# A change to a kernel

A Trainium2 kernel in raw Bass. Each change is traced through the code before it is run; then its result is given, and at the end why.

## The inputs

The reference program's inputs, by name, type and shape:

~~~text
x: float32 [32, 128, 128]
cond_1024: float32 [32, 128]
L0_cond_Wx: float32 [128, 128]
L0_cond_Wh: float32 [128, 128]
L0_cond_b: float32 [128]
L1_cond_w_q: float32 [128, 128]
L1_cond_b_q: float32 [128]
L1_cond_w_k: float32 [128, 128]
L1_cond_b_k: float32 [128]
L1_cond_w_v: float32 [128, 128]
L1_cond_b_v: float32 [128]
L1_cond_w_o: float32 [128, 128]
L1_cond_b_o: float32 [128]
L1_cond_w_f1: float32 [128, 512]
L1_cond_b_f1: float32 [512]
L1_cond_w_f2: float32 [512, 128]
L1_cond_b_f2: float32 [128]
L1_cond_w_ada: float32 [128, 768]
L1_cond_b_ada: float32 [768]
~~~

## The kernel

This version passes the check below. Parts that the changes do not touch are left out, as marked.

~~~python
import math
import numpy as np
import concourse.bass as bass
from concourse import mybir
from contextlib import ExitStack
F32 = mybir.dt.float32
F16 = mybir.dt.float16
I32 = mybir.dt.int32
ALU = mybir.AluOpType
ACT = mybir.ActivationFunctionType
AX = mybir.AxisListType
N, T, D = 32, 128, 128
H, HD = 16, 8
FF = 512
P = 128
TS = P // N
TILES = 4
STEPS = TS * TILES
GROUPS = T // STEPS
GW = TILES * D
PAIRW = 2 * TILES
NT = GROUPS * TILES
NH3 = 3 * H
VW = HD + 1
BATCHES = 4
CHUNKS = FF // P
ROWG = 4
EPS = 1e-7
EPS2 = EPS * EPS
MAXT = float(np.float32(1.0 - 1e-5))
CLIP = math.atanh(MAXT)
LN_EPS = 1e-6
RSQRT_C = 0.375 ** 0.2
RSQRT_A, RSQRT_B = -1.25 / RSQRT_C ** 3, 1.875 / RSQRT_C
RSQRT_BITS = 1594948992.0
def _beta(a, b):
    return math.exp(math.lgamma(a) + math.lgamma(b) - math.lgamma(a + b))
BETA_UP = _beta(HD / 2, 0.5) / _beta(D / 2, 0.5)
SCALE = 1.0 / math.sqrt(HD)
def nn(value):
    return max(value, 0) if isinstance(value, int) else value
class Chain:
    def __init__(self, eng, sem):
        self.eng, self.sem, self.base, self.n, self.per = eng, sem, 0, 0, None
    def start(self, step, per=None, behind=0):
        if per is None and isinstance(step, int) and step == 0:
            return
        if self.per is None:
            self.per = per or self.n
        self.base, self.n = self.per * step, behind
    def add(self, ins):
        self.n += 1
        ins.then_inc(self.sem, 1)
    def sync(self):
        self.eng.wait_ge(self.sem, self.base + self.n)
    def link(self, ins):
        self.add(ins)
        self.sync()
def by_pairs(eng, step):
    for u in range(2):
        step(u, u)
    with eng.Fori(1, GROUPS // 2) as i:
        for u in range(2):
            step(2 * i + u, u)
def by_batches(eng, step, peeled):
    for i in range(peeled):
        for u in range(BATCHES):
            step(i, u)
    with eng.Fori(peeled, N // BATCHES - 1) as i:
        for u in range(BATCHES):
            step(i, u)
    for u in range(BATCHES):
        step(N // BATCHES - 1, u)
def uses(i, u):
    return 2 * i + u // 2 + 1
def build(nc, x, cond, Wx, Wh, b, w_q, b_q, w_k, b_k, w_v, b_v, w_o, b_o, w_f1, b_f1, w_f2, b_f2, w_ada, b_ada, out):
    v_dram = nc.dram_tensor("v_scratch", (N, T, H * VW), F32, kind="Internal").ap()
    o_dram = nc.dram_tensor("o_scratch", (N, T, D), F32, kind="Internal").ap()
    ctx = ExitStack()
    with ctx:
        def sb(name, shape, dt=F32):
            return ctx.enter_context(nc.sbuf_tensor(name, shape, dt))
        def sem(name):
            return ctx.enter_context(nc.semaphore(name))
        def tiles(ap):
            return ap.rearrange("p (k d) -> p k d", k=TILES)
# ... lines 87 to 96 left out
        ident = sb("ident", [P, P])
# ... lines 98 to 104 left out
        X1 = sb("X1", [P, GROUPS * GW])
        X2 = sb("X2", [P, GROUPS * GW])
        XN = [sb(f"XN{i}", [P, NT]) for i in range(2)]
        QK = sb("QK", [P, N, 8, T], F16)
        U1 = X2
        S = sb("S", [P, 20, NT])
        SI = sb("SI", [P, 2, NT], I32)
        MV = sb("MV", [P, NT, 2])
        LA, LB = sb("LA", [P, NT]), sb("LB", [P, NT])
        USS, RU = sb("USS", [P, NT]), sb("RU", [P, NT])
        R3 = sb("R3", [P, 3, NT])
        AL, BE = sb("AL", [P, NT]), sb("BE", [P, NT])
        x_st = [sb(f"x_st{i}", [P, TILES, D]) for i in range(2)]
# ... lines 118 to 124 left out
        SQU = [sb(f"SQU{i}", [P, TILES, D]) for i in range(2)]
        UP = [sb(f"UP{i}", [P, TILES, D]) for i in range(2)]
        uT = [sb(f"uT{i}", [P, GW]) for i in range(2)]
        Tq = [sb(f"Tq{i}", [P, 3, TILES, D]) for i in range(2)]
        SQT = sb("SQT", [P, 3, TILES, D])
        NH = TILES * NH3
        HS = sb("HS", [P, NH + TILES * 3])
        HR = sb("HR", [P, NH + TILES * 3])
        QK12 = [[sb(f"QK12{i}", [P, TILES * H, 4, HD], F16)[:, :, :, :] for i in range(2)]]
        Vaug = sb("Vaug", [P, TILES, H, VW])
        QD = [Tq[i][:, :, :, :].rearrange("p a k d -> p (a k d)").bitcast(F16)[:, 0:4 * ROWG * T]
# ... lines 136 to 146 left out
        def place(width):
            taken[0] += width
            return free[:, taken[0] - width:taken[0]]
        GA = place(GROUPS * GW)
# ... lines 151 to 153 left out
        PA = [tiles(place(GW)) for _ in range(2)]
# ... lines 155 to 158 left out
        RV = sb("RV", [P, 6, TILES])
        ps = ctx.enter_context(nc.psum_tensor("ps", [P, 8, 512], F32))
        rnn_w = sem("rnn_w")
        all_w = sem("all_w")
        x_in = [sem(f"x_in{i}") for i in range(2)]
        x_copied = sem("x_copied")
# ... lines 165 to 174 left out
        h_ready = sem("h_ready")
        rnn_mm = sem("rnn_mm")
# ... lines 177 to 254 left out
        tmp2_ready = sem("tmp2_ready")
        y_done = sem("y_done")
        chain_bn = sem("chain_bn")
        chain_small = sem("chain_small")
        chain_ln = sem("chain_ln")
        chain_centre = sem("chain_centre")
        chain_clip = sem("chain_clip")
        chain_front = sem("chain_front")
        chain_heads = sem("chain_heads")
        chain_pool = sem("chain_pool")
        chain_bn3 = sem("chain_bn3")
        chain_small3 = sem("chain_small3")
        chain_rv = sem("chain_rv")
        x1x2_done = sem("x1x2_done")
        v_in, o_out = ([sem(f"{n}{i}") for i in range(2)] for n in ("v_in", "o_out"))
        o_in = [sem(f"o_in{i}") for i in range(2)]
        y_out = sem("y_out")
        hr_sqrt, low_done = sem("hr_sqrt"), sem("low_done")
        block = ctx.enter_context(nc.Block())
        def dram_pair(ap, i, s):
            v = ap.rearrange("n (i k s) d -> s n i k d", i=GROUPS // 2, s=TS)
            return v[s, :, bass.ds(i, 1), :, :].rearrange("n o k d -> n (o k) d")
        def pair_rows(store, i, s):
            return store[s * N:(s + 1) * N, bass.ds(i * 2 * GW, 2 * GW)].rearrange("n (k d) -> n k d", d=D)
        dram_tile = lambda ap, j, s: ap.rearrange("n (g k s) d -> s n g k d", g=GROUPS, s=TS)[s, :, bass.ds(j, 1), :, :].rearrange("n o k d -> n (o k) d")
        def d_places(j, k):
            src = ps[:, 6 + k % 2, :].bitcast(F16).rearrange("p (g s n) -> p g s n", g=8, s=TS)
            return QK[:, :, :, bass.ds(STEPS * j + TS * k, TS)].rearrange("p n g s -> p g s n"), src
        def rows4(ap, width=D):
            return ap.unsqueeze(1).broadcast_to([P, TILES, width])
        def cols(store, j, width):
            return store[:, bass.ds(j * width, width)]
        def per_tile(numbers, j):
            return cols(numbers, j, TILES).unsqueeze(2).broadcast_to([P, TILES, D])
        def heads(par, i):
            return Tq[par][:, i, :, :].rearrange("p k (h d) -> p (k h) d", d=HD)
        @block.sync
        def _(sp):
            def load_x(j, par):
                for s in range(TS):
                    sp.dma_start(tiles(cols(X1, j, GW))[s * N:(s + 1) * N, :, :], dram_tile(x, j, s)).then_inc(x_in[par], 16)
            load_x(0, 0)
            sp.dma_start(wx_sb[:, :], Wx).then_inc(rnn_w, 16)
# ... lines 298 to 310 left out
            sp.dma_start(w2_sb[:, :, :], w_f2.rearrange("(c p) d -> p c d", p=P)).then_inc(all_w, 16)
            with sp.Fori(1, GROUPS // 2) as i:
                for u in range(2):
                    sp.wait_ge(x_in[u], 64 * i)
                    load_x(2 * i + u, u)
            def store_v(j, par):
                sp.wait_ge(v_ready, j + 1)
                for s in range(TS):
                    sp.dma_start(dram_tile(v_dram, j, s),
                                 Vaug[s * N:(s + 1) * N, :, :, :].rearrange("n k h c -> n k (h c)")).then_inc(v_out, 16)
            by_pairs(sp, store_v)
            sp.wait_ge(v_out, 64 * GROUPS)
            def load_v(n, par):
                sp.dma_start(Vb[par][:, 0:H * VW], v_dram[bass.ds(n, 1), :, :].rearrange("o t c -> (o t) c")).then_inc(v_in[par], 16)
            def store_o(n, par):
                sp.wait_ge(o_norm, n + 1)
                sp.dma_start(o_dram[bass.ds(n, 1), :, :].rearrange("o t d -> (o t) d"), ob[par][:, :]).then_inc(o_out[par], 16)
            for n in range(2):
                load_v(n, n)
            def batch(i, u):
                n, par = BATCHES * i + u, u % 2
                if not (isinstance(n, int) and (n == 0 or n == N - 1)):
                    sp.wait_ge(pv_ps, n)
                    load_v(n + 1, 1 - par)
                if not (isinstance(n, int) and n < 3):
                    store_o(n - 3, 1 - par)
            by_batches(sp, batch, 1)
            for n in range(N - 3, N):
                store_o(n, n % 2)
            for par in range(2):
                sp.wait_ge(o_out[par], 16 * (N // 2))
            def load_o(i, par):
                sp.wait_ge(oT_ps, nn(2 * i - 2))
                for s in range(TS):
                    sp.dma_start(o_ld[par][s * N:(s + 1) * N, :].rearrange("n (k d) -> n k d", d=D), dram_pair(o_dram, i, s)).then_inc(o_in[par], 16)
            for i in range(GROUPS // 2):
                load_o(i, i % 2)
            def store_y(i):
                sp.wait_ge(y_done, 2 * i + 2)
                for s in range(TS):
                    sp.dma_start(dram_pair(out, i, s), pair_rows(X2, i, s)).then_inc(y_out, 16)
            with sp.Fori(0, GROUPS // 2) as i:
                store_y(i)
            sp.wait_ge(y_out, 16 * TS * (GROUPS // 2))
        @block.gpsimd
        def _(pool):
            G = nc.gpsimd
            G.memset(ident[:, :], 0.0).then_inc(pool_chain, 1)
            G.memset(ones_row[:, :], 1.0).then_inc(pool_const, 1)
            G.memset(Vaug[:, :, :, :], 1.0).then_inc(pool_const, 1)
            G.memset(ones[:, :], 1.0).then_inc(pool_chain, 1)
            for i in range(2):
                G.memset(Vb[i][:, :], 0.0).then_inc(pool_const, 1)
            pool.wait_ge(pool_chain, 2)
            G.affine_select(out=ident[:, :], in_=ident[:, :], compare_op=ALU.not_equal, fill=1.0, base=0,
                            pattern=[[-1, P]], channel_multiplier=1).then_inc(pool_chain, 1)
            pool.wait_ge(pool_chain, 3)
            G.tensor_copy(ident16[:, :], ident[:, :]).then_inc(pool_const, 1)
            def copy_x(j, par, loads):
                pool.wait_ge(x_in[par], 64 * loads)
                pool.wait_ge(xT_ps, nn(j - 1))
                G.tensor_tensor(x_st[par][:, :, :], tiles(cols(X1, j, GW)), ones[:, :].unsqueeze(2).broadcast_to([P, TILES, D]),
                                ALU.mult).then_inc(x_copied, 1)
            for j in range(4):
                copy_x(j, j % 2, j // 2 + 1)
            pool.wait_ge(setup_done, 1)
            def modulate(j, par, centred, value):
                pool.wait_ge(centred, value)
                chain1.start(j)
                chain1.link(G.tensor_tensor(U0[par][:, :, :], U0[par][:, :, :], rows4(ada[:, D:2 * D]), ALU.mult))
                G.tensor_tensor(tiles(cols(U1, j, GW)), U0[par][:, :, :], rows4(ada[:, 0:D]), ALU.add).then_inc(u_stored, 1)
            chain1 = Chain(pool, chain_pool)
            def square(j, par):
                pool.wait_ge(u_stored, j + 1)
                pool.wait_ge(uss_done, nn(j - 1))
                G.tensor_tensor(SQU[par][:, :, :], tiles(cols(U1, j, GW)), tiles(cols(U1, j, GW)), ALU.mult).then_inc(squ_done, 1)
            def centre(j, par):
                pool.wait_ge(u_stored, nn(j - 1))
                centre1.start(j)
                centre1.link(G.tensor_tensor(U0[par][:, :, :], tiles(cols(X1, j, GW)), per_tile(LA, j), ALU.mult))
                G.tensor_tensor(U0[par][:, :, :], U0[par][:, :, :], per_tile(LB, j), ALU.subtract).then_inc(u0_done, 1)
            centre1 = Chain(pool, chain_centre)
            def pair(i):
                for u in range(2):
                    copy_x(2 * i + 4 + u, u, i + 3)
                pool.wait_ge(ln_ready, i + 1)
                for u in range(2):
                    centre(2 * i + u, u)
                    modulate(2 * i + u, u, u0_done, 2 * i + u + 1)
                    square(2 * i + u, u)
# ... lines 401 to 407 left out
            def clip_u(j, par, pair):
                pool.wait_ge(ru_ready, pair + 1)
                pool.wait_ge(uT_ps, nn(j - 1))
                G.tensor_tensor(UP[par][:, :, :], tiles(cols(U1, j, GW)), per_tile(RU, j), ALU.mult).then_inc(up_ready, 1)
            def scale_k(j, par):
                pool.wait_ge(hr_ready, j + 1)
                f = HS[:, TILES * H:2 * TILES * H].unsqueeze(2).broadcast_to([P, TILES * H, HD])
                G.tensor_tensor(heads(par, 1), heads(par, 1), f, ALU.mult).then_inc(fk_ready, 1)
            def scale_v(j, par):
                pool.wait_ge(hr_ready, j + 1)
                pool.wait_ge(v_out, 64 * j)
                f = HS[:, 2 * TILES * H:NH].unsqueeze(2).broadcast_to([P, TILES * H, HD])
                G.tensor_tensor(Vaug[:, :, :, 0:HD].rearrange("p k h d -> p (k h) d"), heads(par, 2), f, ALU.mult).then_inc(v_ready, 1)
            def low_parts(j, par, which=(0, 1)):
                for i in which:
                    pool.wait_ge(q1_done, 2 * j + i + 1)
                    if i:
                        pool.wait_ge(fk_ready, j + 1)
                    G.tensor_tensor(QK12[par][i][:, :, 1 + i, :], heads(par, i), QK12[par][i][:, :, 0, :], ALU.subtract).then_inc(low_done, 1)
            def project(j, par, pair=None, which=(0, 1)):
                scale_k(j, par)
                scale_v(j, par)
                if pair is not None:
                    clip_u(j + 2, par, pair)
                low_parts(j, par, which)
# ... lines 433 to 437 left out
            project(1, 1, 1)
            with pool.Fori(1, GROUPS // 2 - 1) as i:
                for u in range(2):
                    project(2 * i + u, u, i + 1)
            project(GROUPS - 2, 0)
            project(GROUPS - 1, 1, which=(0,))
            def gated(j, par):
                pool.wait_ge(p_done, j + 1)
                G.tensor_tensor(tiles(cols(GA, j, GW)), PA[par][:, :, :], rows4(ada[:, 2 * D:3 * D]), ALU.mult).then_inc(ga_ready, 1)
                pool.wait_ge(ga_ready, j + 1)
                pool.wait_ge(r3_done, nn(j - 1))
                G.tensor_tensor(SQ3[par][:, 2, :, :], tiles(cols(GA, j, GW)), tiles(cols(X1, j, GW)), ALU.mult).then_inc(xg_ready, 1)
            by_pairs(pool, gated)
            pool.wait_ge(ab_ready, 1)
            def update(j, done):
                G.tensor_tensor(tiles(cols(GA, j, GW)), tiles(cols(GA, j, GW)), per_tile(BE, j), ALU.mult).then_inc(done, 1)
            by_pairs(pool, lambda j, par: update(j, tmp_ready))
            def modulate3(j, par):
                pool.wait_ge(u0_done3, j + 1)
                G.tensor_tensor(tiles(cols(U3, j, GW)), tiles(cols(U3, j, GW)), rows4(ada[:, 4 * D:5 * D]), ALU.mult).then_inc(um_done3, 1)
            by_pairs(pool, modulate3)
            def gated2(j, par):
                pool.wait_ge(p2_done, j + 1)
                G.tensor_tensor(tiles(cols(GA, j, GW)), PA[par][:, :, :], rows4(ada[:, 5 * D:6 * D]), ALU.mult).then_inc(ga2_ready, 1)
                pool.wait_ge(ga2_ready, j + 1)
                pool.wait_ge(r32_done, nn(j - 1))
                G.tensor_tensor(SQ3[par][:, 2, :, :], tiles(cols(GA, j, GW)), tiles(cols(X2, j, GW)), ALU.mult).then_inc(xg2_ready, 1)
            def clip_u3(j, par):
                pool.wait_ge(uT_ps3, nn(j - 1))
                G.tensor_tensor(UP[par][:, :, :], tiles(cols(U3, j, GW)), per_tile(RU, j), ALU.mult).then_inc(up_ready3, 1)
            def hidden(j, par):
                clip_u3(j + 2, par)
                if not (isinstance(j, int) and j == 0):
                    gated2(j - 1, 1 - par)
            pool.wait_ge(ru_ready3, 1)
# ... lines 473 to 475 left out
            hidden(1, 1)
            with pool.Fori(1, GROUPS // 2 - 1) as i:
                for u in range(2):
                    hidden(2 * i + u, u)
# ... lines 480 to 484 left out
        def _(act):
            A = nc.scalar
            def group(i, par):
                for s in range(STEPS):
                    act.wait_ge(rnn_mm, STEPS * i + s + 1)
                    A.activation(hsT[:, s * N:(s + 1) * N], ps[:, par, s * N:(s + 1) * N], ACT.Tanh).then_inc(h_ready, 1)
            by_pairs(act, group)
            def square_u(j, par, store, stored, summed, squared):
                act.wait_ge(stored, j + 1)
                act.wait_ge(summed, nn(j - 1))
                A.activation(SQU[par][:, :, :], tiles(cols(store, j, GW)), ACT.Square).then_inc(squared, 1)
            def copy_uT(j, par, bank, done, readers, count, copied):
                act.wait_ge(done, j + 1)
                act.wait_ge(readers, nn(count))
                A.activation(uT[par][:, :], ps[:, bank, :], ACT.Copy).then_inc(copied, 1)
            def copy_d(j, k):
                act.wait_ge(d_ps, TILES * j + k + 1)
                A.activation(*d_places(j, k), ACT.Copy).then_inc(d_copied, 1)
# ... lines 503 to 540 left out
            def exps(n, par):
                for hf in range(2):
                    act.wait_ge(s_ps, 2 * n + hf + 1)
                    act.wait_ge(pv_ps, nn(n - 1))
                    A.activation(Pb[par][:, 2 * hf:2 * hf + 2, :, :].rearrange("p j g q -> p (j g q)"),
                                 ps[:, 2 * hf:2 * hf + 2, :].rearrange("p j c -> p (j c)"),
                                 ACT.Exp, scale=SCALE).then_inc(p_ready, 1)
# ... lines 548 to 552 left out
            def squares(j, par, p_sem, sqp, ga_sem, sqg, summed):
                act.wait_ge(p_sem, j + 1)
                act.wait_ge(summed, nn(j - 1))
                A.activation(SQ3[par][:, 0, :, :], PA[par][:, :, :], ACT.Square).then_inc(sqp, 1)
                act.wait_ge(ga_sem, j + 1)
                A.activation(SQ3[par][:, 1, :, :], tiles(cols(GA, j, GW)), ACT.Square).then_inc(sqg, 1)
            def after_attention(j, par):
                act.wait_ge(oT_ps, j + 1)
                act.wait_ge(wo_ps, nn(j - 1))
                A.activation(oT[par][:, :], ps[:, 3 * par, :], ACT.Copy).then_inc(oT_copied, 1)
                if not (isinstance(j, int) and j == 0):
                    squares(j - 1, 1 - par, p_done, sqp_ready, ga_ready, sqg_ready, r3_done)
            by_pairs(act, after_attention)
            squares(GROUPS - 1, 1, p_done, sqp_ready, ga_ready, sqg_ready, r3_done)
            def tanh(n):
                act.wait_ge(na_ready, n)
                A.activation(S[:, 5, :], S[:, 4, :], ACT.Tanh).then_inc(th_ready, 1)
            tanh(1)
            def scaled(j, dst, src, numbers, done):
                for k in range(TILES):
                    at = bass.ds(j * GW + k * D, D)
                    ins = A.activation(dst[:, at], src[:, at], ACT.Copy, scale=numbers[:, bass.ds(TILES * j + k, 1)])
                ins.then_inc(done, 1)
            act.wait_ge(ab_ready, 1)
            by_pairs(act, lambda j, par: scaled(j, X2, X1, AL, ax_ready))
            act.wait_ge(ln_ready3, 1)
            by_pairs(act, lambda j, par: scaled(j, U3, X2, LA, xs_done3))
            by_pairs(act, lambda j, par: square_u(j, par, U3, u_stored3, uss_done3, squ_done3))
            def copy_vT(j, par, c):
                act.wait_ge(f1_ps, CHUNKS * j + c + 1)
                act.wait_ge(f2_ps, nn(TILES * (j - 1)))
                act.wait_ge(vsq_done, nn(CHUNKS * (j - 1)))
                A.activation(vT[par][:, c * GW:(c + 1) * GW], ps[:, 1 + c, :], ACT.Identity, bias=b1[:, c:c + 1]).then_inc(vT_copied, 1)
            def square_v(j, par, c):
                act.wait_ge(vT_copied, CHUNKS * j + c + 1)
                act.wait_ge(ss_ps, nn(j - 1))
                A.activation(vsq[par][:, c * GW:(c + 1) * GW], vT[par][:, c * GW:(c + 1) * GW], ACT.Square).then_inc(vsq_done, 1)
            def root_v(j):
                act.wait_ge(rv_max, j + 1)
                A.activation(RV[:, 1, :], RV[:, 0, :], ACT.Sqrt).then_inc(rv_sqrt, 1)
            def hidden(j, par, last=0):
                for c in range(CHUNKS):
                    square_v(j, par, c)
                    if last < 2:
                        copy_vT(j + 1, 1 - par, c)
                    if c == 0 and not (isinstance(j, int) and j == 0):
                        root_v(j - 1)
                if not last:
                    copy_uT(j + 2, par, 0, uT_ps3, f1_ps, CHUNKS * (j + 1), uT_copied3)
                if not (isinstance(j, int) and j == 0):
                    squares(j - 1, 1 - par, p2_done, sqp2_ready, ga2_ready, sqg2_ready, r32_done)
            copy_uT(0, 0, 0, uT_ps3, f1_ps, 0, uT_copied3)
# ... lines 605 to 608 left out
            hidden(1, 1)
            with act.Fori(1, GROUPS // 2 - 1) as i:
                for u in range(2):
                    hidden(2 * i + u, u)
# ... lines 613 to 617 left out
            act.wait_ge(ab2_ready, 1)
            by_pairs(act, lambda j, par: scaled(j, X2, X2, AL, ax2_ready))
        @block.vector
        def _(dve):
            V = nc.vector
# ... lines 623 to 627 left out
            V.tensor_copy(h0T[:, :], ps[:, 2, 0:N]).then_inc(h_ready, 1)
            V.tensor_copy(cond4[:, :, :], ps[:, 2, 0:N].unsqueeze(1).broadcast_to([P, TS, N])).then_inc(cond_ready, 1)
            def copy_xT(j):
                dve.wait_ge(xT_ps, j + 1)
                dve.wait_ge(xw_ready, j)
                V.tensor_copy(xT_sb[:, :], ps[:, 4, :]).then_inc(xT_copied, 1)
            def add_ada():
                all_rows = {0: 5, 1: 6}
                dve.wait_ge(all_w, (13 + CHUNKS) * 16)
                for half, bank in all_rows.items():
                    c = 3 * D * half
                    dve.wait_ge(ada_ps, half + 1)
                    V.tensor_tensor(ada[:, c:c + 3 * D], ada[:, c:c + 3 * D], ps[:, bank, 0:3 * D], ALU.add).then_inc(ada_used, 1)
                dve.wait_ge(ada_used, 2)
                for c in (D, 4 * D):
                    V.tensor_scalar_add(ada[:, c:c + D], ada[:, c:c + D], 1.0).then_inc(ada_used, 1)
                dve.wait_ge(ada_used, 4)
                V.memset(carry[:, :], 0.0).then_inc(setup_done, 1)
            def statistics(store, j, par, chain):
                for k in range(TILES):
                    chain.add(V.bn_stats(st[par][:, k, :], store[:, bass.ds(j * GW + k * D, D)]))
            def combine(par, chain):
                chain.sync()
                V.memset(carry[:, 1:2], 0.0)
                for k in range(TILES):
                    chain.add(V.bn_aggr(mv[:, k, :], st[par][:, k, :]))
            def keep(j, chain):
                chain.link(V.tensor_copy(MV[:, bass.ds(TILES * j, TILES), :], mv[:, :, :]))
            def states(j, par):
                bn.start(j)
                dve.wait_ge(hT_ready, j + 1)
                dve.wait_ge(x_copied, j + 1)
                V.tensor_tensor(tiles(cols(X1, j, GW)), tiles(cols(X1, j, GW)), tiles(ps[:, 2 + par, :]), ALU.add).then_inc(x1_added, 1)
                dve.wait_ge(x1_added, j + 1)
                V.memset(carry[:, 0:1], 0.0)
                statistics(X1, j, 0, bn)
                combine(0, bn)
                bn.sync()
                keep(j, bn)
            bn = Chain(dve, chain_bn)
            def rsqrt(dst, src, xh, w, chain):
                chain.add(V.tensor_scalar(xh, src, -0.5, None, ALU.mult))
                chain.link(V.tensor_scalar(dst.bitcast(I32), src.bitcast(I32), -0.5, RSQRT_BITS, ALU.mult, ALU.add))
                chain.link(V.tensor_tensor(w, dst, dst, ALU.mult))
                chain.link(V.tensor_tensor(w, w, src, ALU.mult))
                chain.link(V.scalar_tensor_tensor(w, w, RSQRT_A, w, ALU.add, ALU.mult))
                chain.link(V.scalar_tensor_tensor(dst, w, RSQRT_B, dst, ALU.add, ALU.mult))
                chain.link(V.tensor_tensor(w, dst, dst, ALU.mult))
                chain.link(V.tensor_tensor(w, w, xh, ALU.mult))
                chain.link(V.scalar_tensor_tensor(dst, w, 1.5, dst, ALU.add, ALU.mult))
            def ln_coefficients(at, w, xn, chain, ready):
                link, add = chain.link, chain.add
                mean, var = MV[:, at, 0], MV[:, at, 1]
                def row(i):
                    return S[:, i, 0:w]
                link(V.tensor_tensor(row(6), mean, mean, ALU.mult))
                link(V.tensor_tensor(row(7), row(6), var, ALU.add))
# ... lines 685 to 708 left out
                link(V.tensor_scalar(row(6), w2, 1.0 / 15, None, ALU.mult))
                src, to = 6, 7
                for k in (13, 11, 9, 7, 5, 3):
                    link(V.scalar_tensor_tensor(row(to), row(src), 1.0 / k, w2, ALU.add, ALU.mult))
                    src, to = to, src
                link(V.scalar_tensor_tensor(row(to), row(src), 1.0, z_or_m, ALU.add, ALU.mult))
                src, to = to, src
                link(V.scalar_tensor_tensor(row(to), row(13), 0.5 * math.log(2.0), row(src), ALU.mult, ALU.add))
                link(V.tensor_tensor(row(12), row(to), row(9), ALU.mult))
                link(V.tensor_tensor(row(6), row(12), row(12), ALU.mult))
# ... lines 719 to 723 left out
            def sum_u(j, par, squared, summed):
                dve.wait_ge(squared, j + 1)
                V.reduce_sum(cols(USS, j, TILES), SQU[par][:, :, :], AX.X).then_inc(summed, 1)
            def clip_factors(at, w, chain, ready):
                row = lambda i: S[:, i, 0:w]
                chain.link(V.tensor_scalar(row(16), USS[:, at], EPS2, None, ALU.max))
                rsqrt(row(17), row(16), row(18), row(19), chain)
                V.tensor_scalar(RU[:, at], row(17), CLIP, 1.0, ALU.mult, ALU.min).then_inc(ready, 1)
            def row(i):
                return S[:, i, :]
            ln1, clip1, front1 = Chain(dve, chain_ln), Chain(dve, chain_clip), Chain(dve, chain_front)
            def clip_pair(i):
                for u in range(2):
                    sum_u(2 * i + u, u, squ_done, uss_done)
                clip1.start(i)
                dve.wait_ge(uss_done, 2 * i + 2)
                clip_factors(bass.ds(PAIRW * i, PAIRW), PAIRW, clip1, ru_ready)
            def pair(i, last=False, next_xT=True):
                states(2 * i + 1, 1)
                if not last:
                    copy_xT(2 * i + 3)
                ln1.start(i)
                ln_coefficients(bass.ds(PAIRW * i, PAIRW), PAIRW, XN[0], ln1, ln_ready)
                if not last:
                    if next_xT:
                        copy_xT(2 * i + 4)
                    states(2 * i + 2, 0)
                if not (isinstance(i, int) and i == 0):
                    if last:
                        front_pair()
                    clip_pair(i - 1)
            def front_pair():
                dve.wait_ge(ln_ready, GROUPS // 2)
                for par in range(2):
                    at = (GROUPS - 2 + par)
                    dve.wait_ge(u_stored, GROUPS - 3 + par)
                    front1.link(V.tensor_tensor(U0[par][:, :, :], tiles(cols(X1, at, GW)), per_tile(LA, at), ALU.mult))
                    V.tensor_tensor(U0[par][:, :, :], U0[par][:, :, :], per_tile(LB, at), ALU.subtract).then_inc(u0_last, 1)
            copy_xT(0)
# ... lines 763 to 771 left out
            def repeat_parts(j, par):
                dve.wait_ge(low_done, 2 * j + 2)
                q, k = QK12[par]
                V.tensor_copy(q[:, :, 2:4, :].rearrange("p h b d -> p h (b d)"), q[:, :, 0:2, :].rearrange("p h b d -> p h (b d)"))
                V.tensor_copy(k[:, :, 1, :], k[:, :, 0, :])
                V.tensor_copy(k[:, :, 3, :], k[:, :, 2, :]).then_inc(q2_done, 1)
# ... lines 778 to 824 left out
            def mask_q(n, par):
                q = QK[:, bass.ds(n, 1), 0:4, :].rearrange("p o j t -> p (o j) t")
                dve.wait_ge(s_ps, nn(2 * n - 2))
                for g in range(ROWG):
                    ins = V.tensor_scalar(QD[par][:, :, g, :], q, mask[:, g:g + 1], None, ALU.mult)
                ins.then_inc(qd_ready, 1)
            def evacuate(n, par):
                dve.wait_ge(pv_ps, n + 1)
                V.tensor_copy(OTs[par][:, :, :], ps[:, 4 + 3 * par, :].rearrange("p (j q) -> p j q", j=4)).then_inc(ot_copied, 1)
            def normal(n, par, sent):
                dve.wait_ge(o4_ps, n + 1)
                o4 = ps[:, 5 + par, :].rearrange("p (h c) -> p h c", c=32)
                V.reciprocal(rec[par][:, :], o4[:, :, HD]).then_inc(rec_done, 1)
                dve.wait_ge(rec_done, n + 1)
                dve.wait_ge(o_out[par], 16 * sent)
                V.scalar_tensor_tensor(ob[par][:, :].rearrange("p (h d) -> p h d", d=HD), o4[:, :, 0:HD], 1.0 / BETA_UP,
                                       rec[par][:, :].unsqueeze(2).broadcast_to([P, H, HD]), ALU.mult, ALU.mult).then_inc(o_norm, 1)
# ... lines 842 to 845 left out
            def batch(i, u):
                n, par = BATCHES * i + u, u % 2
                first, last = (isinstance(i, int) and i == k for k in (0, N // BATCHES - 1))
                if not (last and u >= 2):
                    mask_q(n + 2, par)
                if not (first and u < 1):
                    evacuate(n - 1, 1 - par)
                if not (first and u < 2):
                    normal(n - 2, par, uses(i, u - 2) - 1)
# ... lines 855 to 858 left out
            def sum3(j, par, sqp, sqg, xg, done):
                dve.wait_ge(sqp, j + 1)
                dve.wait_ge(sqg, j + 1)
                dve.wait_ge(xg, j + 1)
                V.reduce_sum(R3[:, :, bass.ds(TILES * j, TILES)], SQ3[par][:, :, :, :], AX.X).then_inc(done, 1)
            def mobius(xn, n, ready):
                link, add = small.link, small.add
# ... lines 866 to 895 left out
            def after_attention(j, par):
                dve.wait_ge(wo_ps, j + 1)
                V.tensor_tensor(PA[par][:, :, :], tiles(ps[:, 1 + par, :]), rows4(bo[:, :]), ALU.add).then_inc(p_done, 1)
                if not (isinstance(j, int) and j == 0):
                    sum3(j - 1, 1 - par, sqp_ready, sqg_ready, xg_ready, r3_done)
            by_pairs(dve, after_attention)
# ... lines 902 to 905 left out
            def new_x(j, par):
                lag = not (isinstance(j, int) and j == 0)
                if lag:
                    bn3.start(j - 1, per=2 * TILES + 1, behind=TILES)
                    combine(1 - par, bn3)
                dve.wait_ge(ax_ready, j + 1)
                dve.wait_ge(tmp_ready, j + 1)
                V.tensor_tensor(cols(X2, j, GW), cols(X2, j, GW), cols(GA, j, GW), ALU.add).then_inc(x2_done, 1)
                if lag:
                    bn3.sync()
                    keep(j - 1, bn3)
                dve.wait_ge(x2_done, j + 1)
                V.memset(carry[:, 0:1], 0.0)
                statistics(X2, j, par, bn3)
            by_pairs(dve, new_x)
            combine(1, bn3)
            bn3.sync()
            keep(GROUPS - 1, bn3)
            ln_coefficients(bass.ds(0, NT), NT, XN[1], small, ln_ready3)
            dve.wait_ge(ln_ready3, 1)
            def centre(j):
                dve.wait_ge(xs_done3, j + 1)
                V.tensor_tensor(tiles(cols(U3, j, GW)), tiles(cols(U3, j, GW)), per_tile(LB, j), ALU.subtract).then_inc(u0_done3, 1)
            def shift(j):
                dve.wait_ge(um_done3, j + 1)
                V.tensor_tensor(tiles(cols(U3, j, GW)), tiles(cols(U3, j, GW)), rows4(ada[:, 3 * D:4 * D]), ALU.add).then_inc(u_stored3, 1)
            def normalise(j, par):
                centre(j)
                if not (isinstance(j, int) and j == 0):
                    shift(j - 1)
            by_pairs(dve, normalise)
            shift(GROUPS - 1)
            by_pairs(dve, lambda j, par: sum_u(j, par, squ_done3, uss_done3))
            dve.wait_ge(uss_done3, GROUPS)
            clip_factors(bass.ds(0, NT), NT, small, ru_ready3)
            def add_chunks(j, par, hf):
                dve.wait_ge(vsq_done, CHUNKS * j + 2 * hf + 2)
                at = [vsq[par][:, c * GW:(c + 1) * GW] for c in range(CHUNKS)]
                V.tensor_tensor(at[2 * hf], at[2 * hf], at[2 * hf + 1], ALU.add).then_inc(sum_half, 1)
                if hf:
                    dve.wait_ge(sum_half, 2 * j + 2)
                    V.tensor_tensor(at[0], at[0], at[2], ALU.add).then_inc(sum_done, 1)
            rvc = Chain(dve, chain_rv)
            def clip_v(j):
                dve.wait_ge(rv_sqrt, j)
                dve.wait_ge(ss_ps, j + 1)
                V.tensor_scalar(RV[:, 0, :], ps[:, 5, 0:TILES], EPS2, None, ALU.max).then_inc(rv_max, 1)
            def second(j, par):
                rvc.start(j)
                dve.wait_ge(rv_sqrt, j + 1)
                rvc.link(V.tensor_scalar(RV[:, 2, :], RV[:, 1, :], 1.0 / CLIP, 1.0, ALU.mult, ALU.max))
                rvc.link(V.reciprocal(RV[:, 4, :], RV[:, 2, :]))
                dve.wait_ge(f2_ps, TILES * (j + 1))
                for k in range(TILES):
                    ins = V.scalar_tensor_tensor(PA[par][:, k, :], ps[:, 6 + par, k * D:(k + 1) * D], RV[:, 4, k:k + 1], b2[:, :],
                                                 ALU.mult, ALU.add)
                ins.then_inc(p2_done, 1)
            def sum2(j, par):
                sum3(j, par, sqp2_ready, sqg2_ready, xg2_ready, r32_done)
            def hidden(j, par):
                lag, lag2 = (not (isinstance(j, int) and j < n) for n in (1, 2))
                if lag:
                    clip_v(j - 1)
                add_chunks(j, par, 0)
                if lag:
                    second(j - 1, 1 - par)
                add_chunks(j, par, 1)
                if lag2:
                    sum2(j - 2, par)
# ... lines 975 to 981 left out
            def add_x1(j):
                dve.wait_ge(ax2_ready, j + 1)
                V.tensor_tensor(cols(X2, j, GW), cols(X2, j, GW), cols(X1, j, GW), ALU.add).then_inc(x1x2_done, 1)
            def add_update(j):
                dve.wait_ge(tmp2_ready, j + 1)
                dve.wait_ge(x1x2_done, j + 1)
                V.tensor_tensor(cols(X2, j, GW), cols(X2, j, GW), cols(GA, j, GW), ALU.add).then_inc(y_done, 1)
            def final(j, par):
                add_x1(j)
                if not (isinstance(j, int) and j == 0):
                    add_update(j - 1)
            by_pairs(dve, final)
            add_update(GROUPS - 1)
        @block.tensor
        def _(pe):
            mm = nc.tensor.matmul
            turn = nc.tensor.transpose
            def x_transpose(j, par, k):
                if k == 0:
                    pe.wait_ge(x_copied, j + 1)
                    pe.wait_ge(xT_copied, j)
                ins = turn(ps[:, 4, k * P:(k + 1) * P], x_st[par][:, k, :], ident[:, :])
                if k == TILES - 1:
                    ins.then_inc(xT_ps, 1)
            def x_transposes(j, par):
                for k in range(TILES):
                    x_transpose(j, par, k)
            def x_product(j, par, k):
                if k == 0:
                    pe.wait_ge(xT_copied, j + 1)
                ins = mm(ps[:, par, k * P:(k + 1) * P], wx_sb[:, :], xT_sb[:, k * P:(k + 1) * P], start=False, stop=False, skip_group_check=True)
                if k == TILES - 1:
                    ins.then_inc(xw_ready, 1)
            def bias(par, k):
                mm(ps[:, par, k * P:(k + 1) * P], b_row[:, :], ones_row[:, :], start=k == 0, stop=False, skip_group_check=True)
            def rnn_step(i, s, par):
                pe.wait_ge(h_ready, STEPS * i + s + 1)
                rhs = hsT[:, (s - 1) * N:s * N] if s else (hsT[:, (STEPS - 1) * N:] if not (isinstance(i, int) and i == 0) else h0T[:, :])
                for c in range(0, D, 32):
                    ins = mm(ps[c:c + 32, par, s * N:(s + 1) * N], wh_sb[:, c:c + 32], rhs, start=False, stop=s == STEPS - 1,
                             skip_group_check=True)
                ins.then_inc(rnn_mm, 1)
            def h_transpose(i, par, k):
                if k == 0:
                    pe.wait_ge(x1_added, nn(i - 1))
                ins = turn(ps[:, 2 + par, k * P:(k + 1) * P], hsT[:, k * P:(k + 1) * P], ident[:, :])
                if k == TILES - 1:
                    ins.then_inc(hT_ready, 1)
            pe.wait_ge(pool_const, 5)
            pe.wait_ge(pool_chain, 3)
            pe.wait_ge(rnn_w, 64)
            turn(ps[:, 2, 0:N], cond_sb[:, :], ident[0:N, 0:N]).then_inc(condT_ps, 1)
            x_transposes(0, 0)
            for k in range(TILES):
                bias(0, k)
            for k in range(TILES):
                x_product(0, 0, k)
            def ada_piece(n):
                if n == 0:
                    pe.wait_ge(all_w, (13 + CHUNKS) * 16)
                    pe.wait_ge(cond_ready, 1)
                ins = mm(ps[:, 5 + n // 3, (n % 3) * D:(n % 3 + 1) * D], cond4[:, :, :].rearrange("p s n -> p (s n)"),
                         wada_sb[:, n * D:(n + 1) * D], start=True, stop=True)
                if n % 3 == 2:
                    ins.then_inc(ada_ps, 1)
            def group(i, par, last=False):
                ada_at = {0: {9: 0, 11: 1}, 1: {4: 2, 8: 3, 10: 4, 13: 5}}.get(i, {}) if isinstance(i, int) else {}
                x_at, bias_at, product_at = {1: 0, 2: 1, 3: 2, 5: 3}, {6: 0, 7: 1, 9: 2, 10: 3}, {11: 0, 13: 1, 14: 2, 15: 3}
                first = isinstance(i, int) and i == 0
                for s in range(STEPS):
                    rnn_step(i, s, par)
                    if s == 0 and not first:
                        h_transpose(i - 1, 1 - par, TILES - 1)
                    if s % TS == 0 and s:
                        h_transpose(i, par, s // TS - 1)
                    if s in x_at and not last:
                        x_transpose(i + 1, 1 - par, x_at[s])
                    if s in bias_at and not last:
                        bias(1 - par, bias_at[s])
                    if s in product_at and not last:
                        x_product(i + 1, 1 - par, product_at[s])
                    if s in ada_at:
                        ada_piece(ada_at[s])
            group(0, 0)
            group(1, 1)
            with pe.Fori(1, GROUPS // 2 - 1) as i:
                for u in range(2):
                    group(2 * i + u, u)
            group(GROUPS - 2, 0)
            group(GROUPS - 1, 1, last=True)
            pe.wait_ge(h_ready, STEPS * GROUPS + 1)
            h_transpose(GROUPS - 1, 1, TILES - 1)
            def u_transposes(j, par, bank, ready, copied, copies, done):
                pe.wait_ge(ready, j + 1)
                pe.wait_ge(copied, nn(copies))
                for k in range(TILES):
                    ins = turn(ps[:, bank, k * P:(k + 1) * P], UP[par][:, k, :], ident[:, :])
                ins.then_inc(done, 1)
            def split_transposes(j, k, parity, copied=None, count=None):
                if k == 0:
                    pe.wait_ge(q2_done, j + 1)
                if copied is None:
                    pe.wait_ge(d_copied, nn(TILES * j + k - 1))
                else:
                    pe.wait_ge(copied, count)
                dst = ps[:, 6 + k % 2, :].bitcast(F16)
                for g in range(8):
                    h0 = H * k + 4 * (g % 4)
                    src = QK12[parity][g // 4][:, h0:h0 + 4, :, :].rearrange("p h b d -> p (h b d)")
                    ins = turn(dst[:, g * P:(g + 1) * P], src, ident16[:, :])
                ins.then_inc(d_ps, 1)
            def products(j, par, at):
                pe.wait_ge(uT_copied, j + 1)
                for k in at:
                    pe.wait_ge(t_done, nn(TILES * (j - 1) + k + 1))
                    mm(ps[:, 2 + k, 0:3 * D], uT[par][:, k * P:(k + 1) * P], wqkv_sb[:, :], start=True, stop=True).then_inc(qkv_ps, 1)
            def project(j, par, last=0):
                lag, lag2 = (not (isinstance(j, int) and j < n) for n in (1, 2))
                for k in range(2):
                    if lag2:
# ... lines 1102 to 1116 left out
            project(1, 1)
            with pe.Fori(1, GROUPS // 2 - 1) as i:
                for u in range(2):
                    project(2 * i + u, u)
# ... lines 1121 to 1130 left out
            def scores(n, par, hf):
                if hf == 0:
                    pe.wait_ge(qd_ready, n + 1)
                pe.wait_ge(p_ready, nn(2 * n + hf - 1))
                for j in (2 * hf, 2 * hf + 1):
                    ins = mm(ps[:, j, :], QK[:, bass.ds(n, 1), 4 + j, :].rearrange("p o t -> p (o t)"), QD[par][:, j, :, :].rearrange("p g q -> p (g q)"), start=True, stop=True)
                ins.then_inc(s_ps, 1)
            def weighted(n, par, hf, loads):
                if hf == 0:
                    pe.wait_ge(v_in[par], 16 * loads)
                    pe.wait_ge(ot_copied, nn(n - 1))
                pe.wait_ge(p_ready, 2 * n + hf + 1)
                for j in (2 * hf, 2 * hf + 1):
                    for g in range(ROWG):
                        h = 4 * j + g
                        ins = mm(ps[32 * g:32 * g + 32, 4 + 3 * par, j * T:(j + 1) * T], Vb[par][:, VW * h:VW * h + 32],
                                 Pb[par][:, j, g, :], start=True, stop=True)
                if hf == 1:
                    ins.then_inc(pv_ps, 1)
            def back(n, par):
                pe.wait_ge(ot_copied, n + 1)
                pe.wait_ge(o_norm, nn(n - 1))
                for j in range(4):
                    ins = turn(ps[:, 5 + par, j * P:(j + 1) * P], OTs[par][:, j, :], ident[:, :])
                ins.then_inc(o4_ps, 1)
            def batch(i, u):
                n, par = BATCHES * i + u, u % 2
                first = isinstance(i, int) and i == 0
                for hf in range(2):
                    scores(n, par, hf)
                    if not (first and u < 1):
                        weighted(n - 1, 1 - par, hf, uses(i, u - 1))
                if not (first and u < 2):
                    back(n - 2, par)
# ... lines 1165 to 1169 left out
            def o_transposes(j, par):
                pair = j // 2
                pe.wait_ge(o_in[pair % 2], 64 * (pair // 2 + 1))
                pe.wait_ge(oT_copied, nn(j - 1))
                for k in range(TILES):
                    at = TILES * par + k
                    ins = turn(ps[:, 3 * par, k * P:(k + 1) * P], o_ld[pair % 2][:, at * D:(at + 1) * D], ident[:, :])
                ins.then_inc(oT_ps, 1)
            def o_products(j, par):
                pe.wait_ge(oT_copied, j + 1)
                pe.wait_ge(p_done, nn(j - 1))
                for k in range(TILES):
                    ins = mm(ps[:, 1 + par, k * D:(k + 1) * D], oT[par][:, k * P:(k + 1) * P], wo_sb[:, :], start=True, stop=True)
                ins.then_inc(wo_ps, 1)
# ... lines 1184 to 1189 left out
            def f1(j, par, c):
                if c == 0:
                    pe.wait_ge(uT_copied3, j + 1)
                pe.wait_ge(vT_copied, nn(CHUNKS * (j - 1) + c + 1))
                mm(ps[:, 1 + c, :], w1_sb[:, c * P:(c + 1) * P], uT[par][:, :], start=True, stop=True).then_inc(f1_ps, 1)
            def f2(j, par, k):
                if k == 0:
                    pe.wait_ge(vT_copied, CHUNKS * (j + 1))
                    pe.wait_ge(p2_done, nn(j - 1))
                for c in range(CHUNKS):
                    ins = mm(ps[:, 6 + par, k * D:(k + 1) * D], vT[par][:, c * GW + k * P:c * GW + (k + 1) * P], w2_sb[:, c, :],
                             start=c == 0, stop=c == CHUNKS - 1)
                ins.then_inc(f2_ps, 1)
            def squared_norms(j, par):
                pe.wait_ge(sum_done, j + 1)
                pe.wait_ge(rv_max, j)
                for k in range(TILES):
                    ins = mm(ps[:, 5, k:k + 1], vsq[par][:, k * P:(k + 1) * P], ones[:, :], start=True, stop=True)
                ins.then_inc(ss_ps, 1)
# ... lines 1209 to 1232 left out
_INS = ['x', 'cond_1024', 'L0_cond_Wx', 'L0_cond_Wh', 'L0_cond_b', 'L1_cond_w_q', 'L1_cond_b_q', 'L1_cond_w_k',
        'L1_cond_b_k', 'L1_cond_w_v', 'L1_cond_b_v', 'L1_cond_w_o', 'L1_cond_b_o', 'L1_cond_w_f1', 'L1_cond_b_f1',
        'L1_cond_w_f2', 'L1_cond_b_f2', 'L1_cond_w_ada', 'L1_cond_b_ada']
def kernel(**inputs):
# ... lines 1237 to 1242 left out
    for name in _INS:
        a = _np.ascontiguousarray(inputs[name])
        arrays[f"in_{name}_dram"] = a
        args.append(nc.dram_tensor(f"in_{name}_dram", a.shape, _mybir.dt.from_np(a.dtype), kind="ExternalInput").ap())
    args.append(nc.dram_tensor("out_0_dram", (N, T, D), F32, kind="ExternalOutput").ap())
# ... lines 1248 to 1251 left out
~~~

## The check

Each version is built for the chip and then run in the instruction-level simulator with its race detector on. The run must end, and the outputs must be finite and agree with the reference within bounds. A version can fail by a data race, a semaphore race, a deadlock, NaN or inf, wrong values, a read of memory that it has not written, or a refusal by the build. The simulator fills memory that was never written with NaN and refuses most reads of bytes that still belong to an earlier tile. The race detector takes semaphore waits and drains, with what follows from them, as order. Queue order serves between TensorE's matmuls and transposes, except in the row-tile case below; on another engine it does not order a compute instruction's write after an earlier compute instruction's read, whatever the distance. It also counts as data races, when nothing orders them, two engines on one PSUM bank and 32-partition quadrant, reads included; two matmuls from different row tiles of one tiling mode into one bank and quadrant; and two Pool instructions in which different Q7 cores both read or both write the same 16 partitions, the cores being counted from each operand's start partition. A wait on an engine's compute instruction covers its earlier compute instructions. Most reads of SBUF or PSUM bytes last written under another tensor's name are refused, padding included.

## Change 1, to the kernel above

~~~diff
--- before.py
+++ after.py
@@ -274,8 +274,6 @@
         def dram_pair(ap, i, s):
             v = ap.rearrange("n (i k s) d -> s n i k d", i=GROUPS // 2, s=TS)
             return v[s, :, bass.ds(i, 1), :, :].rearrange("n o k d -> n (o k) d")
-        def pair_rows(store, i, s):
-            return store[s * N:(s + 1) * N, bass.ds(i * 2 * GW, 2 * GW)].rearrange("n (k d) -> n k d", d=D)
         dram_tile = lambda ap, j, s: ap.rearrange("n (g k s) d -> s n g k d", g=GROUPS, s=TS)[s, :, bass.ds(j, 1), :, :].rearrange("n o k d -> n (o k) d")
         def d_places(j, k):
             src = ps[:, 6 + k % 2, :].bitcast(F16).rearrange("p (g s n) -> p g s n", g=8, s=TS)
@@ -345,13 +343,12 @@
                     sp.dma_start(o_ld[par][s * N:(s + 1) * N, :].rearrange("n (k d) -> n k d", d=D), dram_pair(o_dram, i, s)).then_inc(o_in[par], 16)
             for i in range(GROUPS // 2):
                 load_o(i, i % 2)
-            def store_y(i):
-                sp.wait_ge(y_done, 2 * i + 2)
+            for first, last in ((0, GROUPS // 2), (GROUPS // 2, GROUPS - 2), (GROUPS - 2, GROUPS)):
+                sp.wait_ge(y_done, last)
                 for s in range(TS):
-                    sp.dma_start(dram_pair(out, i, s), pair_rows(X2, i, s)).then_inc(y_out, 16)
-            with sp.Fori(0, GROUPS // 2) as i:
-                store_y(i)
-            sp.wait_ge(y_out, 16 * TS * (GROUPS // 2))
+                    rows = out.rearrange("n (k s) d -> s n k d", s=TS)[s, :, first * TILES:last * TILES, :]
+                    sp.dma_start(rows, X2[s * N:(s + 1) * N, first * GW:last * GW].rearrange("n (k d) -> n k d", d=D)).then_inc(y_out, 16)
+            sp.wait_ge(y_out, 16 * TS * 3)
         @block.gpsimd
         def _(pool):
             G = nc.gpsimd
@@ -371,7 +368,7 @@
                 pool.wait_ge(xT_ps, nn(j - 1))
                 G.tensor_tensor(x_st[par][:, :, :], tiles(cols(X1, j, GW)), ones[:, :].unsqueeze(2).broadcast_to([P, TILES, D]),
                                 ALU.mult).then_inc(x_copied, 1)
-            for j in range(4):
+            for j in range(1, 4):
                 copy_x(j, j % 2, j // 2 + 1)
             pool.wait_ge(setup_done, 1)
             def modulate(j, par, centred, value):
@@ -656,7 +653,7 @@
             def states(j, par):
                 bn.start(j)
                 dve.wait_ge(hT_ready, j + 1)
-                dve.wait_ge(x_copied, j + 1)
+                dve.wait_ge(x_copied, j)
                 V.tensor_tensor(tiles(cols(X1, j, GW)), tiles(cols(X1, j, GW)), tiles(ps[:, 2 + par, :]), ALU.add).then_inc(x1_added, 1)
                 dve.wait_ge(x1_added, j + 1)
                 V.memset(carry[:, 0:1], 0.0)
@@ -997,10 +994,15 @@
             mm = nc.tensor.matmul
             turn = nc.tensor.transpose
             def x_transpose(j, par, k):
+                first = isinstance(j, int) and j == 0
                 if k == 0:
-                    pe.wait_ge(x_copied, j + 1)
+                    if first:
+                        pe.wait_ge(x_in[0], 64)
+                    else:
+                        pe.wait_ge(x_copied, j)
                     pe.wait_ge(xT_copied, j)
-                ins = turn(ps[:, 4, k * P:(k + 1) * P], x_st[par][:, k, :], ident[:, :])
+                src = X1[:, k * D:(k + 1) * D] if first else x_st[par][:, k, :]
+                ins = turn(ps[:, 4, k * P:(k + 1) * P], src, ident[:, :])
                 if k == TILES - 1:
                     ins.then_inc(xT_ps, 1)
             def x_transposes(j, par):
@@ -1029,13 +1031,12 @@
                     ins.then_inc(hT_ready, 1)
             pe.wait_ge(pool_const, 5)
             pe.wait_ge(pool_chain, 3)
+            x_transposes(0, 0)
             pe.wait_ge(rnn_w, 64)
             turn(ps[:, 2, 0:N], cond_sb[:, :], ident[0:N, 0:N]).then_inc(condT_ps, 1)
-            x_transposes(0, 0)
             for k in range(TILES):
                 bias(0, k)
-            for k in range(TILES):
-                x_product(0, 0, k)
+            x_product(0, 0, 0)
             def ada_piece(n):
                 if n == 0:
                     pe.wait_ge(all_w, (13 + CHUNKS) * 16)
@@ -1048,8 +1049,12 @@
                 ada_at = {0: {9: 0, 11: 1}, 1: {4: 2, 8: 3, 10: 4, 13: 5}}.get(i, {}) if isinstance(i, int) else {}
                 x_at, bias_at, product_at = {1: 0, 2: 1, 3: 2, 5: 3}, {6: 0, 7: 1, 9: 2, 10: 3}, {11: 0, 13: 1, 14: 2, 15: 3}
                 first = isinstance(i, int) and i == 0
+                if first:
+                    x_at = {3: 0, 4: 1, 5: 2, 6: 3}
                 for s in range(STEPS):
                     rnn_step(i, s, par)
+                    if first and s < TILES - 1:
+                        x_product(0, 0, s + 1)
                     if s == 0 and not first:
                         h_transpose(i - 1, 1 - par, TILES - 1)
                     if s % TS == 0 and s:
~~~

### Trace

1. The hunks, in order.
 - `pair_rows` is removed.
 - `store_y` and its Fori become three spans (0,4), (4,6), (6,8), touching X2, out, `y_done` and `y_out`. The final wait becomes 16*4*3 = 192.
 - Pool `copy_x` runs for j = 1..3 instead of 0..3, touching x_st and `x_copied`.
 - `states` waits for `x_copied` >= j instead of j+1.
 - `x_transpose` with j = 0 waits for `x_in[0]` >= 64 and reads X1 directly. Other j wait for `x_copied` >= j.
 - `x_transposes(0, 0)` moves before the `rnn_w` wait. Only `x_product(0, 0, 0)` stays ahead of group 0.
 - In group 0, x_at becomes {3:0, 4:1, 5:2, 6:3}, and `x_product(0, 0, s + 1)` follows rnn steps s = 0, 1, 2 into bank 0.

2. Output stores. The constants are TS = 4, STEPS = 16, GROUPS = 8, GW = 512. `out.rearrange("n (k s) d -> s n k d", s=TS)` gives 32 values of k, with t = 4k + s. X2 column j*512 + kk*128 is global tile 4j + kk, which the old `dram_pair` mapped to t = 16j + 4kk + s, the same place. Span (0,4) covers 16 tiles and columns 0 to 2047. Spans (4,6) and (6,8) cover 8 tiles each, and source and destination shapes agree at [32, 16, 128] and [32, 8, 128]. `pair_rows` has no remaining printed caller.

3. Does every store follow its data? `add_update(j)` increments `y_done` once per group. The waits of 4, 6 and 8 cover groups 0-3, 4-5 and 6-7, and later `final` work writes other column ranges of X2. The twelve DMAs add 192 to `y_out`. The only wait needs the full total, so an early partial count cannot satisfy it. This closes.

4. `x_copied` renumbering. After copy_x(1) the count is 1, after copy_x(2) it is 2, and after copy_x(7) it is 7. PE waits j for j = 1, 4 and 7, which is the matching copy each time. DVE `states(j)` waits j, so its in-place add to X1 follows the Pool read of that group. Some DVE and Pool calls around these are in left-out lines, and nothing is guessed about them.

5. Does `states(0)` overwrite X1 group 0 while PE reads it? Its `x_copied` wait is now 0. It still has `dve.wait_ge(hT_ready, j + 1)`. That increment is on PE's h_transpose(0, 0, 3), issued after x_transposes(0, 0), and a wait on an engine's compute instruction covers its earlier compute instructions. PE itself waited for `x_in[0]` >= 64, so the load is ordered before the add too. Closed.

6. Is the new wait on `x_in[0]` ambiguous? load_x(0, 0) gives 4*16 = 64. SP waits for 64 before issuing load 2 on the same semaphore, so 64 can be met only by the first four DMAs. The source X1[:, k*128:(k+1)*128] is the same fp32 tile that was copied to x_st. `ident` is complete at `pool_chain` >= 3, which PE waits for before the moved call. The operand is in SBUF, the output in bank 4.

7. x_st reuse. copy_x(2) writes x_st[0], now never read for j = 0, and still waits for `xT_ps` >= 1. copy_x(3) writes x_st[1] after `xT_ps` >= 2, which is transposition of j = 1. Closed.

8. Early PE flow and possible deadlock. PE transposes x into bank 4, then cond into bank 2. Bias covers the four 128-column slices of bank 0, with start only at k = 0. x_product(0, 0, 0) waits for `xT_copied` >= 1, and copy_xT(0) needs `xT_ps` >= 1 and `xw_ready` >= 0. At s = 2, x_product(0, 0, 3) raises `xw_ready` to 1. At s = 3, x_transpose(1, 1, 0) finds `xT_copied` >= 1 and needs `x_copied` >= 1. copy_xT(1) then needs `xT_ps` >= 2, reached at s = 6, and `xw_ready` >= 1, already given. The product for group 1 starts at s = 11. No cycle appears.

9. Are the delayed products early enough numerically? Product 0 covers columns 0..127, steps 0 to 3. Product 1 comes after step 0 and is needed at step 4, product 2 comes after step 1 and is needed at step 8, product 3 after step 2 and needed at step 12. All add with start=False onto bias. By queue order the arithmetic is complete in time.

10. Who else touches bank 0 at that time? In rnn_step(0, 0, 0), PE waits for `h_ready` >= 1, writes ps[:, 0, 0:32] and ends with `ins.then_inc(rnn_mm, 1)`. ACT runs `act.wait_ge(rnn_mm, 1)` and `A.activation(hsT[:, 0:32], ps[:, 0, 0:32], ACT.Tanh)`, reading bank 0 on all four quadrants. PE's next instruction is x_product(0, 0, 1), writing ps[:, 0, 128:256], the same bank and all four quadrants.

11. Does anything order those two? In `x_product` the wait `pe.wait_ge(xT_copied, j + 1)` is only for k == 0, so k = 1 has none. `pe.wait_ge(h_ready, 2)`, which would follow the tanh, is in rnn_step(0, 1, 0), after the product. ACT waits only for `rnn_mm` >= 1, placed on the matmul before the product, so it does not cover the product. Disjoint columns do not help: the Trainium skill's PSUM page says a collision goes by bank and 32-partition quadrant, not by address.

12. The pattern repeats. After step 1, x_product(0, 0, 2) writes columns 256..383 beside the tanh of columns 32..63. After step 2, x_product(0, 0, 3) writes 384..511 beside the tanh of 64..95. For other groups, `x_product(i + 1, 1 - par, ...)` and `bias(1 - par, ...)` use the other bank, so the tanh of bank par meets only rnn_step, each guarded by `h_ready`. The original put all four group-0 products before step 0. The hazard is therefore new.

13. Bank 4 with the new x_at: x_transpose(1, 1, 0) waits for `xT_copied` >= 1, so the DVE read of bank 4 is over. ada pieces at s = 9 and 11 use bank 5 and are untouched. Nothing here fails earlier.

14. Weighing. Stores, renumbering, direct X1 read and progress all close. The TensorE write of bank 0 after step 0 and the ScalarE tanh read of bank 0 are unordered on every schedule. The forecast is a data race, of the PSUM bank kind, first between x_product(0, 0, 1) and the tanh of step 0.

Verdict before the run: it fails with a data race (chance of passing: 3 in 100).

### Result

The version failed with a data race.

~~~text
PsumBankConflict: PSUM bank conflict (core 0): Activation READ(ps) and the earlier PE WRITE(ps) both use PSUM bank 0, partitions 0-31, and nothing orders them: the earlier instruction is PE instruction #15 and engine Activation is only synchronized with PE instructions through #14.
Prior Instruction I-4221 :  PE Matmult out=[dt.float32@ps_set+128:[[4096, 128], [1, 128]]] in=[dt.float32@xT_sb_set+128:[[512, 128], [1, 128]], dt.float32@wx_sb_set:[[128, 128], [1, 128]]] start_tensor_calc=False stop_tensor_calc=False tile_size=(128, 128) tile_position=(0, 0) 
Current Instruction I-911 : ACT Activation wait:S[rnn_mm]>=1 out=[dt.float32@hsT_set:[[512, 128], [1, 32]]] in=[dt.float32@ps_set:[[4096, 128], [1, 32]], 0, 1, 0] func=ActivationFunctionType.Tanh  update:S[h_ready]++1
  Fi
~~~

## Trying a fix

Steps 10 and 11 found this fault: Activation's tanh read of bank 0 is ordered through PE instruction #14, the last matmul of step 0, while #15 is `x_product(0, 0, 1)`, writing at `ps_set+128`. Each later product needs the preceding tanh before it and the next `rnn_mm` after it.

~~~diff
--- before.py
+++ after.py
@@ -1053,7 +1053,8 @@
                     x_at = {3: 0, 4: 1, 5: 2, 6: 3}
                 for s in range(STEPS):
+                    if first and 0 < s < TILES:
+                        pe.wait_ge(h_ready, s + 1)
+                        x_product(0, 0, s)
                     rnn_step(i, s, par)
-                    if first and s < TILES - 1:
-                        x_product(0, 0, s + 1)
                     if s == 0 and not first:
                         h_transpose(i - 1, 1 - par, TILES - 1)
~~~

Products 1 to 3 now follow `h_ready` >= 2, 3 and 4, so the preceding tanh is over, and the next tanh waits for an `rnn_mm` issued after the product. Columns from 128 on are still filled before step 4 needs them. `xw_ready` rises at step 3, before `copy_xT(1)` can have `xT_ps` >= 2, so no cycle appears. A left-out use of `x_copied` could still hide a second fault; that risk is small. Chance of passing: 90 in 100.

The patched version passed the check.

The run confirms, under the checker and not on a chip, that the two `h_ready` and `rnn_mm` waits order products 1 to 3 against the tanh. The patch cures the fault and keeps every other part of the change, the new `x_at` included. It gives up the overlap of these products with the tanh before them. The wait at the head of `rnn_step` repeats the new one at steps 1 to 3. No run tested each hunk alone.

## Why change 1 failed

The deciding rule is in the Trainium skill's PSUM page: two engines conflict by bank and 32-partition quadrant, disjoint columns included. Before the change, all four products preceded the matmul that raises `rnn_mm`, so ACT's wait covered them.

The hazard is real on trn2: that page measured collisions that return wrong data to the reader. Whether these two accesses overlap in time on a chip was not run.

The trace in hindsight. The forecast was right, and steps 10 and 11 decided it. Recounted: `y_out` totals 3 * 4 * 16 = 192, and products 2 and 3 write columns 256..383 and 384..511 beside the tanh reads of columns 32..63 and 64..95, as step 12 has it. Step 4 noted left-out DVE and Pool calls; the verdict did not rest on them. The patched version keeps the three-span stores, the direct read of X1, the `x_copied` renumbering and the new `x_at`, so its pass supports the closings of steps 2 to 7 and 13 under the checker. It issues each delayed product in the next pass of the loop, but still between the same two RNN steps as in steps 8 and 9. What differs in PE's order of work is the wait before each product. `xw_ready` now rises in the pass s = 3, ahead of that pass's `rnn_step`, and the columns are still filled before steps 4, 8 and 12 need them.

To carry over. When a matmul is moved into a loop whose steps signal another engine to read the same PSUM bank and 32-partition quadrant, check whether it falls after the matmul carrying that increment and before the wait for the read to finish; other columns of the bank do not separate the two.
